# A change to a kernel

A Trainium2 kernel in raw Bass. Each change is traced through the code before it is run; then its result is given, and at the end why.

## The inputs

The reference program's inputs, by name, type and shape:

~~~text
L0_attn_x: float32 [16, 512, 128]
L0_attn_qkv_w: float32 [384, 128]
L0_attn_qkv_b: float32 [384]
L0_attn_proj_w: float32 [128, 128]
L0_attn_proj_b: float32 [128]
L0_ffn_router_w: float32 [160, 128]
L0_ffn_expert_bias: float32 [160]
L0_ffn_w_gate: float32 [160, 64, 128]
L0_ffn_w_down: float32 [160, 128, 64]
L0_ffn_w_gate_shared: float32 [64, 128]
L0_ffn_w_down_shared: float32 [128, 64]
L0_c: float32 [16, 128]
L0_wmod: float32 [128, 768]
~~~

## The kernel

This version passes the check below. Parts that the changes do not touch are left out, as marked.

~~~python
from contextlib import ExitStack
import concourse.bass as bass
import concourse.mybir as mybir
from concourse.alu_op_type import AluOpType as ALU
F32, BF16, I32, U32 = mybir.dt.float32, mybir.dt.bfloat16, mybir.dt.int32, mybir.dt.uint32
ACT = mybir.ActivationFunctionType
AX = mybir.AxisListType
P = 128
NB, S, D = 16, 512, 128
# ... lines 10 to 19 stand in the diff
K_RUNS = ((0, (0, 1, 2)), (3, (0, 1)), (5, (0,)))
EPS = 1e-5
SCALE = 1.0 / HD ** 0.5
NEG = -3.0e38
WROW = INTER + D
TAKEN = float(2 ** 18)
TILES = 8
# ... lines 27 to 33 stand in the diff
    def done(self, ins, name):
        assert self.names[self.k % len(self.names)] == name, (name, self.names[self.k % len(self.names)])
        self.k += 1
        ins.then_inc(self.sem, 1)
    def wait(self, eng, name, n):
        wait(eng, self.sem, n * len(self.names) + self.names.index(name) + 1)
def wait(eng, sem, value):
    if value > 0:
        eng.wait_ge(sem, value)
def merge(*streams):
    timed = []
    for order, (steps, start, end, *lag) in enumerate(streams):
        share = (end - start) / len(steps)
        for k, step in enumerate(steps):
            for j, (name, f) in enumerate(step.items()):
                at = start + share * (k + 0.5 + j * (lag[0] if lag else 0.9) / max(len(step) - 1, 1))
                timed.append((at, order, k, j, {name: f}))
    return [t[-1] for t in sorted(timed, key=lambda t: t[:4])]
def run(eng_name, eng, steps):
    for step in steps:
        if eng_name in step:
            step[eng_name](eng)
def build(nc, x, wts, brow, wexp, wds, const, constb, restb, out):
    with ExitStack() as ctx:
        def sb(name, shape, dt=F32):
            return ctx.enter_context(nc.sbuf_tensor(name, shape, dt))
        def sem(name):
            return ctx.enter_context(nc.semaphore(name))
# ... lines 62 to 66 left out
        ends_d = nc.dram_tensor("page_ends", (1, NB * NE), F32, kind="Internal").ap()
        table_d = nc.dram_tensor("page_table", (PCOL * P,), I32, kind="Internal").ap()
        nw = wts.shape[1]
        w_all = sb("w_all", [P, nw])
        col = {}
        at = 0
# ... lines 73 to 83 left out
        ident = c_all[:, 2 * S:2 * S + P]
        iota_e = c_all[:, 2 * S + P:2 * S + P + NE]
        page_no = c_all[:, 2 * S + P + NE:2 * S + P + NE + PCOL]
# ... lines 87 to 96 stand in the diff
        mod = sb("mod", [P, 6, NB])
        gsign = sb("gsign", [P, 2, NB])
        gabs = sb("gabs", [P, 2, NB])
# ... lines 100 to 103 left out
        vh = sb("vh", [P, NB, S])
# ... lines 105 to 107 left out
        ke = sb("ke", [P, 2, 2, S], BF16)
        prob = sb("prob", [P, 20, S])
        v_ext = sb("v_ext", [P, NT, H, 32])
        stat = sb("stat", [P, NT, 6])
# ... lines 112 to 124 stand in the diff
        rmax_T = sb("rmax_T", [64, 3 * P], BF16)
        oT = sb("oT", [P, 2, S])
# ... lines 127 to 136 left out
        h2 = sb("h2", [P, NT, D])
# ... lines 138 to 153 left out
        junk = on_att[:, :, :].rearrange("p a t -> p (a t)").bitcast(BF16)[:, 0:TOPK * NE] \
            .rearrange("p (k e) -> p k e", k=TOPK)
        page_bc = sb("page_bc", [P, 2, NE])
        rows = sb("rows", [1, 2, 2, NE])
        filled = sb("filled", [1, NE], BF16)
        fill = sb("fill", [1, NE])
# ... lines 160 to 162 left out
        endp = sb("endp", [1, 2, NE])
        curd = sb("curd", [1, NE])
        bank = [ctx.enter_context(nc.psum_tensor(f"bank{i}", [P, 512], F32)) for i in range(8)]
        MX, ST, PV, MA, MB = bank[0:2], bank[2:5], bank[5], bank[6], bank[7]
        s_const, s_x, s_zero, s_set, s_zfill, s_rest = (
            sem(n) for n in ("s_const", "s_x", "s_zero", "s_set", "s_zfill", "s_rest"))
        s_modd, s_modp, s_moda = sem("s_modd"), sem("s_modp"), sem("s_moda")
        s_eb, s_ebd = sem("s_eb"), sem("s_ebd")
        pre_d = Events(sem("pre_d"), ["stats", "aggr", "var", "xn", "q_a", "q_b", "q", "k_a", "k_b", "k"])
        pre_g = Events(sem("pre_g"), ["rstd", "q_rest", "q_3", "k_rest", "k_3"])
        pre_a = Events(sem("pre_a"), ["hT", "q_1", "q_2", "k_1", "v", "k_2"])
        pre_p = Events(sem("pre_p"), ["T", "q_a", "q_b", "k_a", "k_b", "v"])
        s_store = {"q": sem("s_store_q"), "k": sem("s_store_k")}
        s_mxp, s_mxd = sem("s_mxp"), sem("s_mxd")
        fin_d = Events(sem("fin_d"), ["m1", "rest", "m2", "m3"])
        s_finp, s_fina, s_mstore = sem("s_finp"), sem("s_fina"), sem("s_mstore")
        s_ldm = [sem(f"s_ldm{c}") for c in range(4)]
        s_lde = [sem(f"s_lde{c}") for c in range(4)]
        s_exp, s_exa = sem("s_exp"), sem("s_exa")
        s_pv, s_ov, s_ot, s_rd, s_on, s_vx = (sem(n) for n in ("s_pv", "s_ov", "s_ot", "s_rd", "s_on", "s_vx"))
        post_p = Events(sem("post_p"), ["onT", "proj", "attT", "h2T", "log0", "log1", "cnt", "bc", "z0", "z1", "h2"])
        post_a = Events(sem("post_a"), ["onT", "att", "h2T", "h2T_keep", "log0", "log1", "sig", "bc", "h2"])
        post_d = Events(sem("post_d"), ["x1", "stats", "aggr", "var", "xn", "v8", "i8", "cut", "chosen",
                                        "w1", "w2", "w3", "w4", "w5", "total", "newp_i", "newp", "endp", "curd0", "jump", "filled", "fill",
                                        "curd1", "curd2", "open",
                                        "step0", "zs0", "place0", "pos0", "at0", "step1", "zs1", "place1", "pos1", "at1",
                                        "pos_s", "pos_all", "wts", "same"])
# ... lines 190 to 196 stand in the diff
        eb_left = logit[0:1, 2, :]
        def plain_rows(e, n):
            for w, d in enumerate((qd, kd)):
                e.dma_start(d[bass.ds(n, 1), :, MAXROW:64].rearrange("o a r (g t) -> (r g) (o a) t", t=S),
                            rest_rows[:, w:w + 1, :].broadcast_to([P, 2, S])).then_inc(s_rest, 16)
        setup = [
            {"sp": lambda e: [
                e.dma_start(xr[:, 0:NT, :], x[0].rearrange("(t p) d -> p t d", p=P)).then_inc(s_x, 16),
                e.dma_start(w_all[:, :], wts).then_inc(s_const, 16),
# ... lines 206 to 209 left out
                e.dma_start(rest_rows[:, :, :].rearrange("p w t -> p (w t)"), restb).then_inc(s_const, 16),
# ... lines 211 to 214 left out
            {"pool": lambda e: [
# ... lines 216 to 218 left out
             "dve": lambda e: [
# ... lines 220 to 222 left out
                e.memset(fill[:, :], 0.0).then_inc(s_set, 1),
                e.memset(endp[:, 1, :], float(NE)).then_inc(s_set, 1),
                e.wait_ge(s_const, 96),
                e.tensor_scalar(rows[:, 0, 1, :], iota_e[0:1, :], float(P), float(P), ALU.mult, ALU.add).then_inc(s_set, 1),
# ... lines 227 to 240 left out
            {"dve": lambda e: [
# ... lines 242 to 249 left out
                e.scalar_tensor_tensor(out=mod[:, 2::3, :], in0=gsign[:, :, :], scalar=-1.0, in1=gabs[:, :, :],
                                       op0=ALU.add, op1=ALU.mult).then_inc(s_modd, 1),
                e.tensor_scalar(mod[:, 1::3, :], mod[:, 1::3, :], 1.0, None, ALU.add).then_inc(s_modd, 1),
                e.tensor_scalar(bpv[:, :], MA[:, 6 * NB:6 * NB + 1], col["bp"], None, ALU.add).then_inc(s_modd, 1),
                e.wait_ge(s_modd, 10),
                e.tensor_scalar(ga_bp[:, :], mod[:, 2, :], bpv[:, 0:1], None, ALU.mult).then_inc(s_modd, 1),
                e.tensor_copy(eb_cut[0], eb_row[:, :]).then_inc(s_eb, 1),
                e.wait_ge(s_eb, 1),
                e.tensor_tensor(eb_left, eb_row[:, :], eb_cut[0], ALU.subtract).then_inc(s_eb, 1),
# ... lines 259 to 261 left out
                e.tensor_tensor(eb_cut[2], eb_left, eb_cut[1], ALU.subtract).then_inc(s_eb, 1)]},
# ... lines 263 to 273 left out
        def mcol(j, n):
            return mod[:, j, bass.ds(n, 1)]
        def x_loads(first, last):
            return [{"sp": lambda e: e.dma_start(
# ... lines 278 to 285 stand in the diff
            e.dma_start(dst, src).then_inc(s_zfill, 16)
# ... lines 287 to 293 stand in the diff
                if n < 4:
                    e.wait_ge(s_x, (16, 32, 48, 80)[n])
# ... lines 296 to 311 left out
            def norm(e, half):
                if half == 0:
                    pre_g.wait(e, "rstd", n)
# ... lines 315 to 320 left out
            def tr(e):
                pre_d.wait(e, "xn", n)
# ... lines 323 to 334 left out
            for w, prev in (("q", None), ("k", "q")):
# ... lines 336 to 374 left out
                def store(e, w=w):
                    pre_g.wait(e, w + "_3", n)
                    stacks = (qd if w == "q" else kd)[bass.ds(n, 1)].rearrange("o a r (g t) -> (o a) r g t", t=S)
                    for first, parts in (Q_RUNS if w == "q" else K_RUNS):
                        m = len(parts)
                        for par in range(2):
                            dst = stacks[par, first * 8:(first + m) * 8].rearrange("(s r) g t -> (r g) s t", s=m)
                            src = part[w][par * 64:(par + 1) * 64, parts[0]:parts[0] + (1 if w == "q" else m), :]
                            e.dma_start(dst, src.broadcast_to([64, m, S]) if w == "q" and m > 1 else src) \
                             .then_inc(s_store[w], 16)
# ... lines 385 to 402 left out
        UNITS = 10
# ... lines 404 to 409 left out
        def max_loads(n, quads):
            def load(e, c):
                if c == 0:
                    wait(e, s_rest, 32 * (n + 1))
                for w in "qk":
                    wait(e, s_store[w], 16 * 6 * (n + 1))
                wait(e, s_mxp, n * 4 * UNITS + (c - 1) * UNITS)
                e.dma_start(qm[:, c % 2, :, :].rearrange("p h t -> p (h t)"), stack(qd, n, c)).then_inc(s_ldm[c], 16)
                e.dma_start(km[:, c % 2, :, :].rearrange("p h t -> p (h t)"), stack(kd, n, c)).then_inc(s_ldm[c], 16)
            return [{"sp": lambda e, c=c: load(e, c)} for c in quads]
        def max_unit(n, g):
            c, u = divmod(g, UNITS)
            par = 1 - u % 2
            rows_ = slice(64 * par, 64 * par + 64)
# ... lines 424 to 431 left out
            def product(e, k):
                h, i, c0 = pieces[k]
# ... lines 434 to 472 left out
            def store(e):
                wait(e, s_fina, n + 1)
                for par in range(2):
                    dst = qd[bass.ds(n, 1), par].rearrange("o r t -> (o r) t")[MAXROW:MAXROW + 3, :]
                    e.dma_start(dst.rearrange("r (g t) -> g r t", t=P),
                                rmax_T[32 * par:32 * par + 32, :].rearrange("g (r t) -> g r t", t=P)) \
                     .then_inc(s_mstore, 16)
# ... lines 480 to 486 left out
        def exp_loads(n, quads):
            def load(e, c):
                wait(e, s_mstore, 32 * (n + 1))
                wait(e, s_exp, n * 4 * UNITS + (c - 1) * UNITS)
                e.dma_start(qe[:, c % 2, :, :].rearrange("p h t -> p (h t)"), stack(qd, n, c)).then_inc(s_lde[c], 16)
                e.dma_start(ke[:, c % 2, :, :].rearrange("p h t -> p (h t)"), stack(kd, n, c)).then_inc(s_lde[c], 16)
            return [{"sp": lambda e, c=c: load(e, c)} for c in quads]
        def exp_unit(n, g):
            c, u = divmod(g, UNITS)
            par = u % 2
            rows_ = slice(64 * par, 64 * par + 64)
# ... lines 498 to 503 left out
            def product(e, k):
                h, j, c0 = pieces[k]
# ... lines 506 to 540 left out
        def attend(q):
# ... lines 542 to 550 left out
            def product(e, j):
# ... lines 552 to 555 left out
                for g in range(4):
                    u, c0 = exp_place(g // 2, g % 2, j)
# ... lines 558 to 586 left out
        def core(i):
# ... lines 588 to 592 left out
            split, turn, keep, store = max_end(nm) if nm is not None else (None,) * 4
# ... lines 594 to 619 left out
            return steps
        def scatter(e, n, t, k):
# ... lines 622 to 632 stand in the diff
            return a[:, :, :].rearrange("p t (o k) -> p t o k", o=1).broadcast_to([P, NT, TOPK, TOPK])
        def post(n):
            steps = []
            P_, A_, D_, G_ = post_p, post_a, post_d, post_g
            def on_turn(e):
                e.wait_ge(s_on, 4 * (n + 1))
                A_.wait(e, "h2", n - 1)
# ... lines 640 to 732 left out
            def cut(e, half):
# ... lines 734 to 743 left out
            def count(e):
                D_.wait(e, "chosen", n)
                for t in range(NT):
                    last = e.matmul(MB[0:1, 0:NE], onesb[:, 0:1], chosen[:, t, :], start=(t == 0), stop=(t == NT - 1))
                P_.done(last, "cnt")
# ... lines 749 to 767 left out
            now, then = n % 2, (n + 1) % 2
            paging = (
# ... lines 770 to 772 left out
                ("endp", lambda e: e.tensor_tensor_scan(endp[:, now, :], newp[:, :], zero_row[:, :],
                                                        endp[:, then, NE - 1:NE], ALU.add, ALU.add)),
# ... lines 775 to 778 left out
                ("fill", lambda e: e.scalar_tensor_tensor(out=fill[:, :], in0=newp[:, :], scalar=-float(P),
                                                          in1=total[:, :], op0=ALU.mult, op1=ALU.add)),
                ("curd1", lambda e: e.scalar_tensor_tensor(out=curd[:, :], in0=endp[:, now, :], scalar=float(P),
                                                           in1=rows[:, now, 1, :], op0=ALU.mult, op1=ALU.subtract)),
# ... lines 783 to 794 stand in the diff
                    wait(e, s_ends, 16 * n)
                    D_.wait(e, "curd1", n - 1)
# ... lines 797 to 799 left out
            def spread(e):
# ... lines 801 to 803 left out
            def spread_keep(e):
                P_.wait(e, "bc", n)
# ... lines 806 to 817 stand in the diff
                        A_.wait(e, "bc", n)
                    else:
# ... lines 820 to 827 left out
                def where(e, half=half):
                    z = MB[:, 0:2 * NE].rearrange("p (t k) -> p t k", k=NE)
                    wide = [page_bc[:, a:a + 1, :].broadcast_to([P, 2, NE]) for a in range(2)]
                    P_.wait(e, f"z{half}", n)
                    A_.wait(e, "bc", n)
                    D_.done(e.scalar_tensor_tensor(out=step_p[:, :, :], in0=z, scalar=TAKEN, in1=wide[0],
                                                   op0=ALU.is_ge, op1=ALU.mult), f"step{half}")
                    if half == 1:
                        D_.wait(e, "at0", n)
                    D_.done(e.tensor_tensor(place[:, :, :], z, wide[1], ALU.add), f"zs{half}")
                    D_.wait(e, f"zs{half}", n)
                    D_.done(e.tensor_tensor(place[:, :, :], place[:, :, :], step_p[:, :, :], ALU.add), f"place{half}")
# ... lines 840 to 888 left out
        def scatters(n):
            return [{"pool": lambda e, t=t, k=k: scatter(e, n, t, k)} for t in range(NT) for k in range(TOPK)]
        s_gbd, s_gbp, s_gba = (sem(n) for n in ("s_gbd", "s_gbp", "s_gba"))
        s_shu, s_sha, s_shw, s_shd, s_shx = (sem(n) for n in ("s_shu", "s_sha", "s_shw", "s_shd", "s_shx"))
# ... lines 893 to 898 left out
        def gate_step(q):
            def dg(e):
# ... lines 901 to 903 left out
                else:
                    e.wait_ge(s_gbp, q)
# ... lines 906 to 908 left out
            def mm(e):
                if q == 0:
                    pre_a.wait(e, "v", NB - 1)
# ... lines 912 to 914 left out
                e.matmul(MA[:, :], ones_sq, hT[:, :], start=True, stop=True).then_inc(s_gbp, 1)
            def take(e):
                if q == 0:
                    e.wait_ge(s_mxp, NB * 4 * UNITS)
                e.wait_ge(s_gbp, q + 1)
                half, at = divmod(4 * q, 8)
                e.activation(gb_half[half][:, at:at + 4, :].rearrange("p a d -> p (a d)"), MA[:, :],
                             ACT.Identity).then_inc(s_gba, 1)
# ... lines 923 to 950 stand in the diff
                        last = e.tensor_tensor(wds_g[b][rows_, :], wds_sb[rows_, :], gb(2 * m + half)[rows_, :], ALU.mult)
                    last.then_inc(s_shw, 1)
# ... lines 953 to 975 stand in the diff
            if i >= -1:
                streams.append((core(i), 0.0, 0.98, 0.95))
            if 0 <= i < NB:
                streams.append((exp_loads(i, (0,)), 0.03, 0.03))
                streams.append((exp_loads(i, (1,)), 0.28, 0.28))
                streams.append((exp_loads(i, (2,)), 0.53, 0.53))
                streams.append((exp_loads(i, (3,)), 0.78, 0.78))
            if i <= 0:
# ... lines 984 to 990 stand in the diff
            if i < NB - 2:
                streams.append((pre(i + 2), 0.02, 0.90, 0.6))
# ... lines 993 to 998 stand in the diff
                streams.append((post(i - 1)[:HALF], 0.53, 0.98, 0.6))
            if 3 <= i <= NB:
                streams.append((scatters(i - 3)[SHARE:], 0.0, 0.44))
# ... lines 1002 to 1013 stand in the diff
        h_g = [ke[:, 0, i, :].bitcast(F32) for i in range(2)]
        y_sb = v_ext[:, :, :, :].rearrange("p t h d -> p (t h d)").rearrange("p (g j d) -> p g j d", g=4, j=GRP)
        y8 = vh[:, :, :].rearrange("p n t -> p (n t)").rearrange("p (i k d) -> p i k d", i=TILES, k=TOPK)
        o_sb = oT[:, :, :].rearrange("p a t -> p (a t)").rearrange("p (i d) -> p i d", d=D)
        s_wl = [sem(f"s_wl{g}") for g in range(DEEP)]
        s_xl = [sem(f"s_xl{g}") for g in range(DEEP)]
# ... lines 1020 to 1079 stand in the diff
            e.wait_ge(s_YD, G + 1)
            e.wait_ge(s_YA, G + 1)
            e.dma_start(b_rows(results, G), y_sb[:, G % 4, :, :].rearrange("p j d -> p (j d)")).then_inc(s_ys[G % 4], 16)
        def b_step(G):
# ... lines 1084 to 1089 stand in the diff
                                       x_in[:, G % DEEP, q, :], ident)
                last.then_inc(s_T, 1)
            def xt(e):
                e.wait_ge(s_T, G + 1)
                wait(e, s_G, G - 1)
                if G < SWITCH:
                    e.tensor_copy(x_T[G % 2], TX[G % 2][:, :]).then_inc(s_XT, 1)
                else:
                    e.wait_ge(s_XT, G)
# ... lines 1099 to 1105 stand in the diff
                    last = e.matmul(GT[G % 2][half:half + 64, (j // 2) * P:(j // 2 + 1) * P],
                                    w_in[:, G % DEEP, j, 0:INTER], x_T[G % 2][:, j * P:(j + 1) * P],
                                    start=True, stop=True)
                last.then_inc(s_G, 1)
            def silu(e, G=G - 1):
                e.wait_ge(s_G, G + 1)
                wait(e, s_Y, G - 1)
                e.activation(h_g[G % 2], GT[G % 2][:, 0:2 * P], ACT.Silu).then_inc(s_H, 1)
            def down(e, G=G - 2):
                e.wait_ge(s_H, G + 1)
                wait(e, s_YD, G - 1)
                wait(e, s_YA, G - 1)
                for j in range(GRP):
                    half = 64 * (j % 2)
                    last = e.matmul(YP[G % 2][j % 2][:, (j // 2) * D:(j // 2 + 1) * D],
                                    h_g[G % 2][half:half + 64, (j // 2) * P:(j // 2 + 1) * P],
                                    w_in[half:half + 64, G % DEEP, j, INTER:WROW], start=True, stop=True)
                last.then_inc(s_Y, 1)
            def y_out(e, par, s_mine, G=G - 2):
                e.wait_ge(s_Y, G + 1)
                wait(e, s_ys[G % 4], 16 * (G // 4))
                dst = y_sb[:, G % 4, par::2, :]
                src = YP[G % 2][par][:, 0:2 * D].rearrange("p (j d) -> p j d", d=D)
                if par == 0 and G < SWITCH:
                    e.tensor_copy(dst, src).then_inc(s_mine, 1)
                else:
                    wait(e, s_mine, G)
                    e.activation(dst, src, ACT.Identity).then_inc(s_mine, 1)
# ... lines 1134 to 1146 left out
                    for name, fs in (("pe", pe), ("dve", dve), ("act", act)) if fs}
        s_gt = [sem(f"s_gt{i}") for i in range(TILES)]
# ... lines 1149 to 1156 stand in the diff
            for t in range(NT):
                i, T = (n * NT + t) % TILES, n * NT + t
                sum_d.wait(e, "sum", T - TILES)
# ... lines 1160 to 1164 left out
        def combine(e, T):
            n, t, i = T // NT, T % NT, T % TILES
            weights = wts_all[:, bass.ds(n, 1), t * TOPK:(t + 1) * TOPK].rearrange("p o (k c) -> p (o k) c", c=1)
            e.wait_ge(s_gt[i], 16 * TOPK * (T // TILES + 1))
# ... lines 1169 to 1171 left out
            sum_d.done(e.tensor_reduce(o_sb[:, i, :], y8[:, i, :, :].rearrange("p k d -> p d k"), AX.X, ALU.add), "sum")
            sum_d.wait(e, "sum", T)
# ... lines 1174 to 1181 left out
        def spread_rows(e):
            t = [buf.rearrange("p (n k) -> p n k", k=NT * TOPK).bitcast(I32)
                 for buf in (rest[:, :], rot_a[:, :], rot_b[:, :])]
            p_ = pos_all[:, :, :].bitcast(I32)
            e.wait_ge(s_shd, NB // 2)
            e.tensor_scalar(t[0], p_, 9, 9, ALU.logical_shift_right, ALU.logical_shift_left).then_inc(s_pos, 1)
            e.tensor_scalar(t[1], p_, 127, 2, ALU.bitwise_and, ALU.logical_shift_left).then_inc(s_pos, 1)
            e.tensor_scalar(t[2], p_, 7, 3, ALU.logical_shift_right, ALU.bitwise_and).then_inc(s_pos, 1)
            e.wait_ge(s_pos, 3)
# ... lines 1191 to 1234 stand in the diff
        block.sync(program("sp"))
        block.gpsimd(program("pool"))
# ... lines 1237 to 1239 left out
def kernel(L0_attn_x, L0_attn_qkv_w, L0_attn_qkv_b, L0_attn_proj_w, L0_attn_proj_b, L0_ffn_router_w,
# ... lines 1241 to 1248 left out
    h2, par, d = np.arange(8), np.arange(2), np.arange(HD)
# ... lines 1250 to 1253 left out
    wts = np.concatenate([
# ... lines 1255 to 1258 left out
    wexp = np.concatenate([wg, np.concatenate([wd, wd], axis=1)], axis=2).reshape(NE * P, WROW)
    freqs = (1.0 / 10000.0 ** (np.arange(HD // 2, dtype=np.float32) / np.float32(HD // 2))).astype(np.float32)
    angle = np.arange(S, dtype=np.float32)[:, None] * freqs[None, :]
# ... lines 1262 to 1268 stand in the diff
    late = np.where(np.arange(P // 2)[:, None] > np.arange(P)[None, :], -1e9, 0.0)
    cut = P // 2 + P * np.arange(NT)
    at = np.arange(S)
# ... lines 1272 to 1287 left out
~~~

## The check

Each version is built for the chip and then run in the instruction-level simulator with its race detector on. The run must end, and the outputs must be finite and agree with the reference within bounds. A version can fail by a data race, a semaphore race, a deadlock, NaN or inf, wrong values, a read of memory that it has not written, or a refusal by the build. The simulator fills memory that was never written with NaN and refuses most reads of bytes that still belong to an earlier tile. The race detector takes semaphore waits and drains, with what follows from them, as order. Queue order serves between TensorE's matmuls and transposes, except in the row-tile case below; on another engine it does not order a compute instruction's write after an earlier compute instruction's read, whatever the distance. It also counts as data races, when nothing orders them, two engines on one PSUM bank and 32-partition quadrant, reads included; two matmuls from different row tiles of one tiling mode into one bank and quadrant; and two Pool instructions in which different Q7 cores both read or both write the same 16 partitions, the cores being counted from each operand's start partition. A wait on an engine's compute instruction covers its earlier compute instructions. Most reads of SBUF or PSUM bytes last written under another tensor's name are refused, padding included.

## Change 1, to the kernel above

~~~diff
--- before.py
+++ after.py
@@ -10,10 +10,14 @@
 NT = S // P
 H, HD = 16, 8
 NE, TOPK, INTER = 160, 8, 64
-NPAGE = NE + NB * S * TOPK // P
 GRP = 4
-NGRP = NPAGE // GRP
-PCOL = -(-NPAGE // P)
+LATE = 14
+SPAN = S * TOPK // P
+NPAGE1 = NE + LATE * SPAN
+NPAGE = 2 * NE + NB * SPAN
+NGRP1, NGRP = NPAGE1 // GRP, NPAGE // GRP
+PCOL1 = -(-LATE * SPAN // P)
+PCOL = PCOL1 - (-(NB - LATE) * SPAN // P)
 SLOTS = 8
 MAXROW = 48
 Q_RUNS = ((0, (0, 0, 0)), (3, (1, 1)), (5, (2,)))
@@ -27,7 +31,7 @@
 DEEP = 8
 AHEAD = 4
 SWITCH = 56
-PUTS = 68
+PUTS = 70
 class Events:
     def __init__(self, sem, names):
         self.sem, self.names, self.k = sem, names, 0
@@ -87,10 +91,12 @@
         cb_all = sb("cb_all", [P, 10 * P], BF16)
         identb, upper, onesb, pick_lo, pick_hi, late = (cb_all[:, i * P:(i + 1) * P] for i in range(6))
         mask_w = cb_all[:, 6 * P:10 * P]
-        masked = sb("masked", [P, 2, S], BF16)
+        shelf = sb("shelf", [P, 10, S], BF16)
+        part = {"q": shelf[:, 0:3, :], "k": shelf[:, 3:6, :]}
+        masked, rest_rows = shelf[:, 6:8, :], shelf[:, 8:10, :]
+        work = sb("work", [P, 6, S])
         ones_row = sb("ones_row", [1, P])
         zero_row = sb("zero_row", [1, NE])
-        rest_rows = sb("rest_rows", [P, 2, S], BF16)
         mhalf = sb("mhalf", [P, NT])
         silu_c = sb("silu_c", [P, NB])
         sig_c = sb("sig_c", [P, NB])
@@ -112,13 +118,8 @@
         mv = sb("mv", [P, NT, 2])
         var = sb("var", [P, NT])
         rstd = sb("rstd", [P, NT])
-        xn = sb("xn", [P, NT, D])
-        hT = sb("hT", [P, S])
-        rot_a = sb("rot_a", [P, S])
-        rot_b = sb("rot_b", [P, S])
-        full = sb("full", [P, S])
-        rest = sb("rest", [P, S])
-        part = {"q": sb("q_part", [P, 3, S], BF16), "k": sb("k_part", [P, 3, S], BF16)}
+        xn = work[:, 0, :].rearrange("p (t d) -> p t d", d=D)
+        hT, rest, full, rot_a, rot_b = (work[:, k, :] for k in range(1, 6))
         rmax = sb("rmax", [P, 2, 8, NT])
         rmax_rest = sb("rmax_rest", [P, 64])
         rmax_part = sb("rmax_part", [P, 3, 64], BF16)
@@ -190,7 +191,8 @@
         post_g = Events(sem("post_g"), ["rstd", "hit", "four", "two", "wts"])
         s_scat = sem("s_scat")
         s_ends = sem("s_ends")
-        s_tab, s_tabd, s_pos = sem("s_tab"), sem("s_tabd"), sem("s_pos")
+        s_tab, s_tabd, s_pos = [sem("s_tab1"), sem("s_tab2")], [sem("s_tabd1"), sem("s_tabd2")], sem("s_pos")
+        s_new = sem("s_new")
         SETDONE = 7
         eb_all = logit[0:1, 0:2, :].rearrange("p t k -> p (t k)").bitcast(BF16)[:, 0:3 * NE]
         eb_cut = [eb_all[:, k * NE:(k + 1) * NE] for k in range(3)]
@@ -278,8 +280,14 @@
                 xr[:, first * NT:last * NT, :].rearrange("p (n t) d -> p n t d", t=NT),
                 x[first:last].rearrange("n (t p) d -> p n t d", p=P)).then_inc(s_x, 16)}]
         ZG = 4
-        Z0 = (NE // GRP + S * TOPK // P // GRP) // ZG
-        ZN = S * TOPK // P // GRP // ZG
+        ZN = SPAN // GRP // ZG
+        Z0 = NE // GRP // ZG + ZN
+        Z1 = NPAGE1 // GRP // ZG
+        Z2 = (NPAGE - NPAGE1) // GRP // ZG
+        def second(n):
+            return Z2 * min(n, LATE) // LATE
+        def zeros(n):
+            return Z0 + ZN * n + second(n) if n < LATE else Z1 + Z2
         def clear(e, z):
             dst = pages[bass.ds(z * (ZG * GRP * P), ZG * GRP * P), :].rearrange("(b p r) c -> p b (r c)", b=ZG, p=P)
             src = free_rows[:, :, :].rearrange("p (o r) c -> p o (r c)", o=1).broadcast_to([P, ZG, GRP * D])
@@ -287,7 +295,9 @@
         def first_clears():
             return [{"sp": lambda e, z=z: [e.wait_ge(s_set, SETDONE), clear(e, z)]} for z in range(Z0)]
         def clears(n):
-            return [{"sp": lambda e, z=z: clear(e, n * ZN + (Z0 - ZN + z))} for z in range(ZN)]
+            own = range(Z0 + ZN * (n - 1), Z0 + ZN * n) if n < LATE else range(0)
+            return [{"sp": lambda e, z=z: clear(e, z)}
+                    for z in [*own, *range(Z1 + second(n - 1), Z1 + second(n))]]
         def pre(n):
             steps = []
             def ln(e):
@@ -622,11 +632,14 @@
             if t == 0 and k == 0:
                 post_d.wait(e, "pos_s", n)
                 post_a.wait(e, "h2", n)
-                wait(e, s_zfill, 16 * (Z0 + ZN * n))
+                wait(e, s_zfill, 16 * zeros(n))
             e.indirect_dma_start(
                 out=pages, in_=h2[:, t, :], in_offset=None,
                 out_offset=bass.IndirectOffsetOnAxis(ap=pos_s[:, t * TOPK + k:t * TOPK + k + 1], axis=0),
             ).then_inc(s_scat, 16)
+        def ends_store(e, n):
+            post_d.wait(e, "endp", n)
+            e.dma_start(ends_d[:, bass.ds(n * NE, NE)], endp[:, n % 2, :]).then_inc(s_ends, 16)
         def over_rank(a):
             return a[:, :, :].rearrange("p t (k o) -> p t k o", o=1).broadcast_to([P, NT, TOPK, TOPK])
         def over_place(a):
@@ -783,12 +796,22 @@
                 ("curd2", lambda e: e.scalar_tensor_tensor(out=curd[:, :], in0=newp[:, :], scalar=0.0, in1=curd[:, :],
                                                            op0=ALU.is_gt, op1=ALU.mult)),
                 ("open", lambda e: e.tensor_tensor(rows[:, then, 1, :], rows[:, now, 1, :], curd[:, :], ALU.add)))
+            def restart(e):
+                D_.wait(e, "open", n - 1)
+                e.wait_ge(s_ends, 16 * n)
+                e.memset(fill[:, :], 0.0).then_inc(s_new, 1)
+                e.memset(endp[:, then, :], float(NPAGE1 + NE)).then_inc(s_new, 1)
+                e.tensor_scalar(rows[:, now, 1, :], iota_e[0:1, :], float(P), float((NPAGE1 + 1) * P), ALU.mult, ALU.add) \
+                 .then_inc(s_new, 1)
+                e.wait_ge(s_new, 3)
             def page_op(e, k):
                 name, f = paging[k]
                 if k == 0:
                     P_.wait(e, "cnt", n)
                     if n == 0:
                         e.wait_ge(s_set, SETDONE)
+                    if n == LATE:
+                        restart(e)
                 elif name != "filled":
                     D_.wait(e, paging[k - 1][0], n)
                 if name == "endp":
@@ -806,12 +829,10 @@
                 D_.wait(e, "place1", n - 1)
                 A_.done(e.activation(page_bc[:, :, :].rearrange("p a k -> p (a k)"), MB[:, 0:2 * NE],
                                      ACT.Identity), "bc")
-            def ends_store(e):
-                D_.wait(e, "endp", n)
-                e.dma_start(ends_d[:, bass.ds(n * NE, NE)], endp[:, now, :]).then_inc(s_ends, 16)
             for k in range(0, len(paging), 3):
                 steps.append({"dve": lambda e, k=k: [page_op(e, kk) for kk in range(k, min(k + 3, len(paging)))]})
-            steps.append({"pe": spread, "act": spread_keep, "sp": ends_store})
+            steps.append({"pe": spread, "act": spread_keep, "sp": lambda e: ends_store(e, n)} if n < NB - 1 else
+                         {"pe": spread, "act": spread_keep})
             for half in range(2):
                 def rank(e, half=half):
                     if half == 0:
@@ -923,28 +944,30 @@
             return {"dve": dg, "pe": mm, "act": take}
         hs = [rot_a, rot_b]
         wds_g = [full[:, 0:D], full[:, D:2 * D]]
-        SH_UP, SH_DOWN = bank[0:2], [bank[2:4], [bank[4], bank[6]]]
+        SH_UP, SH_DOWN = bank[5], [bank[6], bank[5]]
         def shared():
             up_steps, down_steps = [], []
             for m in range(NB // 2):
                 b = m % 2
                 def up(e, m=m, b=b):
                     if m == 0:
-                        e.wait_ge(s_fina, NB)
+                        e.wait_ge(s_on, 4 * NB)
                         e.wait_ge(s_gba, 4)
+                        e.wait_ge(s_tabd[0], TABDONE[0])
                     post_a.wait(e, "h2T_keep", 2 * m + 1)
-                    wait(e, s_sha, m - 1)
+                    wait(e, s_shx, 2 * m)
                     for half in range(2):
-                        last = e.matmul(SH_UP[b][64 * half:64 * half + 64, :], col["wgs"], vh[:, 2 * m + half, :],
+                        last = e.matmul(SH_UP[64 * half:64 * half + 64, :], col["wgs"], vh[:, 2 * m + half, :],
                                         start=True, stop=True)
                     last.then_inc(s_shu, 1)
                 def act(e, m=m, b=b):
                     e.wait_ge(s_shu, m + 1)
                     wait(e, s_shd, m - 1)
-                    e.activation(hs[b][:, :], SH_UP[b][:, :], ACT.Silu).then_inc(s_sha, 1)
+                    e.activation(hs[b][:, :], SH_UP[:, :], ACT.Silu).then_inc(s_sha, 1)
                 def scale(e, m=m, b=b):
                     if m == 0:
                         e.wait_ge(s_gba, 4)
+                        e.wait_ge(s_tabd[0], TABDONE[0])
                     wait(e, s_shd, m - 1)
                     for half in range(2):
                         rows_ = slice(64 * half, 64 * half + 64)
@@ -953,23 +976,21 @@
                 def down(e, m=m, b=b):
                     e.wait_ge(s_sha, m + 1)
                     e.wait_ge(s_shw, m + 1)
-                    wait(e, s_shx, 2 * (m - 1))
                     for t in range(NT):
                         for half in range(2):
                             rows_ = slice(64 * half, 64 * half + 64)
-                            last = e.matmul(SH_DOWN[b][half][:, t * D:(t + 1) * D], hs[b][rows_, t * P:(t + 1) * P],
+                            last = e.matmul(SH_DOWN[half][:, t * D:(t + 1) * D], hs[b][rows_, t * P:(t + 1) * P],
                                             wds_g[b][rows_, :], start=True, stop=True)
                     last.then_inc(s_shd, 1)
                 def add(e, m=m, b=b):
                     e.wait_ge(s_shd, m + 1)
                     for half in range(2):
                         e.tensor_tensor(seq(2 * m + half), seq(2 * m + half),
-                                        SH_DOWN[b][half][:, :].rearrange("p (t d) -> p t d", d=D), ALU.add) \
+                                        SH_DOWN[half][:, :].rearrange("p (t d) -> p t d", d=D), ALU.add) \
                          .then_inc(s_shx, 1)
                 up_steps.append({"pe": up, "act": act, "dve": scale})
                 down_steps.append({"pe": down, "dve": add})
-            return [up_steps[0]] + [st for m in range(1, NB // 2) for st in (up_steps[m], down_steps[m - 1])] \
-                + [down_steps[-1]]
+            return [st for m in range(NB // 2) for st in (up_steps[m], down_steps[m])]
         HALF, SHARE = 17, 18
         def turn_a(i):
             streams = []
@@ -984,7 +1005,7 @@
                 streams.append((first_clears()[(0, 1, 5)[i + 2]:(1, 5, Z0)[i + 2]], 0.2, 0.9))
                 if i > -2:
                     streams.append((x_loads(2, 4) if i == -1 else x_loads(4, 9) + x_loads(9, NB), 0.1, 0.6))
-            elif i < NB:
+            elif i <= LATE:
                 streams.append((clears(i), 0.3, 0.7))
             if -2 < i < NB - 2:
                 streams.append(([{"sp": lambda e: plain_rows(e, i + 2)}], 0.05, 0.05))
@@ -993,6 +1014,7 @@
                 streams.append((max_loads(i + 2, (0, 1)), 0.93, 0.96))
             if i == NB - 1:
                 streams.append(([gate_step(q) for q in range(4)], 0.05, 0.6))
+                streams.append((table(0), 0.55, 0.9))
             if 2 <= i <= NB:
                 streams.append((post(i - 2)[HALF:], 0.0, 0.46, 0.6))
             if 1 <= i < NB:
@@ -1002,12 +1024,11 @@
             if 2 <= i < NB:
                 streams.append((scatters(i - 2)[:SHARE], 0.54, 0.99))
             return merge(*streams)
-        small = sb("small", [P, 4, PCOL])
-        tab = part["q"][0:1, :, :].rearrange("p a t -> p (a t)").bitcast(I32)[:, 0:PCOL * P]
+        small = sb("small", [P, 3, PCOL])
+        tab = ke[0:1, 1, :, :].rearrange("p a t -> p (a t)").bitcast(I32)
         table_i = sb("table_i", [P, PCOL], I32)
+        ends_bc = shelf[:, :, :].rearrange("p a t -> p (a t)").bitcast(F32)
         arena = prob[:, :, :].rearrange("p a b -> p (a b)")
-        ends_bc = arena[:, 0:NB * NE]
-        ends_junk = arena[:, NB * NE:4 * NB * NE].bitcast(BF16).rearrange("p (c e) -> p c e", c=PCOL)
         w_in = arena[:, 0:DEEP * GRP * WROW].rearrange("p (g j w) -> p g j w", g=DEEP, j=GRP)
         x_in = arena[:, DEEP * GRP * WROW:DEEP * GRP * (WROW + D)].rearrange("p (g q c) -> p g q c", g=DEEP, q=GRP)
         x_T = [qe[:, i, :, :].rearrange("p h t -> p (h t)").bitcast(F32) for i in range(2)]
@@ -1020,60 +1041,97 @@
         s_ys = [sem(f"s_ys{g}") for g in range(4)]
         s_T, s_XT, s_G, s_H, s_Y, s_YD, s_YA = (sem(n) for n in ("s_T", "s_XT", "s_G", "s_H", "s_Y", "s_YD", "s_YA"))
         LAST = NB - 1
-        table = [
-            {"sp": lambda e: [
-                e.wait_ge(s_ends, 16 * NB),
-                wait(e, s_pv, 4 * NB),
-                e.dma_start(ends_bc, ends_d[0, :].partition_broadcast(P)).then_inc(s_tab, 16)]},
-            {"dve": lambda e: [
-                e.wait_ge(s_tab, 16),
-                post_d.wait(e, "wts", LAST),
-                [e.tensor_scalar(ends_junk[:, c, :], ends_bc, page_no[:, c:c + 1], 0.0, ALU.is_le, ALU.add,
-                                 accum_out=small[:, 0, c:c + 1]) for c in range(PCOL)],
-                [e.tensor_scalar(junk[:, c, 0:NB], ends_bc.rearrange("p (n k) -> p n k", k=NE)[:, :, NE - 1],
-                                 page_no[:, c:c + 1], 0.0, ALU.is_le, ALU.add,
-                                 accum_out=small[:, 1, c:c + 1]) for c in range(PCOL)][-1].then_inc(s_tabd, 1),
-                e.wait_ge(s_tabd, 1),
-                e.scalar_tensor_tensor(out=small[:, 2, :], in0=small[:, 1, :], scalar=-float(NE), in1=small[:, 0, :],
-                                       op0=ALU.mult, op1=ALU.add).then_inc(s_tabd, 1),
-                e.tensor_scalar(small[:, 3, :], page_no, float(NE), None, ALU.is_lt).then_inc(s_tabd, 1),
-                e.wait_ge(s_tabd, 3),
-                e.tensor_tensor(small[:, 0, :], page_no, small[:, 2, :], ALU.subtract).then_inc(s_tabd, 1),
-                e.wait_ge(s_tabd, 4),
-                e.tensor_tensor(small[:, 0, :], small[:, 0, :], small[:, 3, :], ALU.mult).then_inc(s_tabd, 1),
-                e.wait_ge(s_tabd, 5),
-                e.tensor_tensor(small[:, 0, :], small[:, 0, :], small[:, 2, :], ALU.add).then_inc(s_tabd, 1),
-                e.wait_ge(s_tabd, 6),
-                e.tensor_scalar(table_i[:, :], small[:, 0, :], float(P), float((NE - 1) * P), ALU.mult, ALU.min)
-                 .then_inc(s_tabd, 1)]},
-            {"sp": lambda e: [
-                e.wait_ge(s_tabd, 7),
-                e.dma_start(table_d.rearrange("(c p) -> p c", p=P), table_i[:, :],
-                            allow_slow_non_contiguous=True).then_inc(s_tab, 16),
-                e.wait_ge(s_tab, 32),
-                e.dma_start(tab[:, :], table_d.rearrange("(o c) -> o c", o=1)).then_inc(s_tab, 16),
-                e.wait_ge(s_tab, 48)]},
-        ]
-        TX, GT, YP = bank[0:2], bank[2:4], [bank[4:6], bank[6:8]]
+        SETS = ((0, LATE, 0, PCOL1), (LATE, NB, PCOL1, PCOL))
+        TABDONE = [2 * (last - first) + 2 for _, _, first, last in SETS]
+        def table(k):
+            n0, n1, c0, c1 = SETS[k]
+            ends, done = ends_bc[:, n0 * NE:n1 * NE], s_tabd[k]
+            if k == 0:
+                ends_junk, last_junk = work[:, 3:6, :], work[:, 2, :]
+            else:
+                ends_junk, last_junk = work[:, 0:1, :], work[:, 1, :]
+            ends_junk = ends_junk.rearrange("p a t -> p (a t)").bitcast(BF16)[:, 0:(n1 - n0) * NE]
+            last_junk = last_junk.bitcast(BF16).rearrange("p (c n) -> p c n", n=2 * NB)[:, :, 0:n1 - n0]
+            def load(e):
+                if k == 0:
+                    e.wait_ge(s_mxd, NB * 4 * UNITS)
+                    e.wait_ge(s_rest, 32 * NB)
+                    for w in "qk":
+                        e.wait_ge(s_store[w], 16 * 6 * NB)
+                else:
+                    ends_store(e, NB - 1)
+                e.wait_ge(s_ends, 16 * n1)
+                e.dma_start(ends, ends_d[0, n0 * NE:n1 * NE].partition_broadcast(P)).then_inc(s_tab[k], 16)
+            def count(e, c):
+                if c == c0:
+                    e.wait_ge(s_tab[k], 16)
+                    if k == 0:
+                        pre_a.wait(e, "k_2", NB - 1)
+                        pre_g.wait(e, "k_3", NB - 1)
+                    else:
+                        e.wait_ge(s_gbp, 4)
+                wait(e, done, 2 * (c - c0))
+                e.tensor_scalar(ends_junk, ends, page_no[:, c:c + 1], 0.0, ALU.is_le, ALU.add,
+                                accum_out=small[:, 0, c:c + 1]).then_inc(done, 1)
+                e.tensor_scalar(last_junk[:, c - c0, :], ends.rearrange("p (n k) -> p n k", k=NE)[:, :, NE - 1],
+                                page_no[:, c:c + 1], 0.0, ALU.is_le, ALU.add,
+                                accum_out=small[:, 1, c:c + 1]).then_inc(done, 1)
+            def expert(e):
+                e.wait_ge(done, 2 * (c1 - c0))
+                e.scalar_tensor_tensor(out=small[:, 2, c0:c1], in0=small[:, 1, c0:c1], scalar=-float(NE),
+                                       in1=small[:, 0, c0:c1], op0=ALU.mult, op1=ALU.add).then_inc(done, 1)
+                e.wait_ge(done, 2 * (c1 - c0) + 1)
+                e.tensor_scalar(table_i[:, c0:c1], small[:, 2, c0:c1], float(P), float((NE - 1) * P), ALU.mult, ALU.min) \
+                 .then_inc(done, 1)
+            def store(e):
+                e.wait_ge(done, TABDONE[k])
+                e.dma_start(table_d[c0 * P:c1 * P].rearrange("(c p) -> p c", p=P), table_i[:, c0:c1],
+                            allow_slow_non_contiguous=True).then_inc(s_tab[k], 16)
+            return [{"sp": load}] + [{"dve": lambda e, c=c: count(e, c)} for c in range(c0, c1)] \
+                + [{"dve": expert, "sp": store}]
+        def table_in(e, k):
+            n0, n1, c0, _ = SETS[k]
+            e.wait_ge(s_tab[k], 32)
+            e.dma_start(tab[:, n0 * SPAN:n1 * SPAN], table_d[c0 * P:c0 * P + (n1 - n0) * SPAN].rearrange("(o c) -> o c", o=1)) \
+             .then_inc(s_tab[k], 16)
+        TX = bank[0:2]
+        GT = [bank[2][:, 2 * P * b:2 * P * (b + 1)] for b in range(2)]
+        YP = [[bank[3 + par][:, 2 * D * b:2 * D * (b + 1)] for par in range(2)] for b in range(2)]
         def b_rows(d, G):
             return d[bass.ds(G * GRP * P, GRP * P), :].rearrange("(p q) d -> p (q d)", q=GRP)
+        def entry(G):
+            if G < NE // GRP or NGRP1 <= G < NGRP1 + NE // GRP:
+                return None
+            return G * GRP - NE if G < NGRP1 else G * GRP - 2 * NE
+        def weights_in(G):
+            return 16 * sum(1 if entry(g) is None else GRP for g in range(G % DEEP, G + 1, DEEP))
         def b_load(e, k):
-            _, wrow = nc.values_load_multi_w_load_instructions(
-                tab[0:1, bass.ds(k * 4 * GRP, 4 * GRP)], engines=[mybir.EngineType.SP],
-                min_val=0, max_val=(NE - 1) * P,
-                skip_runtime_bounds_check_because="every entry is a count, at least 0, and cut at the last expert")
+            at = entry(4 * k)
+            if at is not None:
+                _, wrow = nc.values_load_multi_w_load_instructions(
+                    tab[0:1, bass.ds(at, 4 * GRP)], engines=[mybir.EngineType.SP],
+                    min_val=0, max_val=(NE - 1) * P,
+                    skip_runtime_bounds_check_because="every entry is a count, at least 0, and cut at the last expert")
             for g in range(4):
                 G = 4 * k + g
                 wait(e, s_Y, G - DEEP + 1)
                 if G >= DEEP:
                     e.wait_ge(s_xl[(G - AHEAD) % DEEP], 16 * ((G - AHEAD) // DEEP + 1))
-                for j in range(GRP):
-                    e.dma_start(w_in[:, G % DEEP, j, :], wexp[bass.ds(wrow[g * GRP + j], P), :]) \
+                if at is None:
+                    first = (G if G < NGRP1 else G - NGRP1) * GRP * P
+                    e.dma_start(w_in[:, G % DEEP, :, :],
+                                wexp[first:first + GRP * P, :].rearrange("(j p) w -> p j w", p=P)) \
                      .then_inc(s_wl[G % DEEP], 16)
+                else:
+                    for j in range(GRP):
+                        e.dma_start(w_in[:, G % DEEP, j, :], wexp[bass.ds(wrow[g * GRP + j], P), :]) \
+                         .then_inc(s_wl[G % DEEP], 16)
                 if G >= DEEP:
                     rows_in(e, G)
         def rows_in(e, G):
             wait(e, s_T, G - DEEP + 1)
+            if G == NGRP1:
+                e.wait_ge(s_scat, 16 * NT * TOPK * NB)
             e.dma_start(x_in[:, G % DEEP, :, :].rearrange("p q c -> p (q c)"), b_rows(pages, G)) \
              .then_inc(s_xl[G % DEEP], 16)
         def y_store(e, G):
@@ -1084,6 +1142,8 @@
             pe, dve, act = [], [], []
             def tr(e):
                 e.wait_ge(s_xl[G % DEEP], 16 * (G // DEEP + 1))
+                if G == 0:
+                    e.wait_ge(s_fina, NB)
                 wait(e, s_XT, G - 1)
                 for q in range(GRP):
                     last = e.transpose(TX[G % 2][:, :].rearrange("d (p q) -> d q p", q=GRP)[:, q, :],
@@ -1099,7 +1159,7 @@
                     e.activation(x_T[G % 2], TX[G % 2][:, :], ACT.Identity).then_inc(s_XT, 1)
             def gate(e, G=G - 1):
                 e.wait_ge(s_XT, G + 1)
-                e.wait_ge(s_wl[G % DEEP], 16 * GRP * (G // DEEP + 1))
+                e.wait_ge(s_wl[G % DEEP], weights_in(G))
                 wait(e, s_H, G - 1)
                 for j in range(GRP):
                     half = 64 * (j % 2)
@@ -1149,8 +1209,9 @@
         s_o = [sem(f"s_o{i}") for i in range(TILES)]
         sum_d = Events(sem("sum_d"), ["mul", "sum", "gate", "fin"])
         def gathers(e, n):
-            ready = NE // GRP // 4 + 2 * (n + 1)
+            ready = (NE // GRP if n < LATE else 2 * NE // GRP) // 4 + SPAN // GRP // 4 * (n + 1)
             if n == 0:
+                e.wait_ge(s_shu, NB // 2)
                 e.wait_ge(s_pos, 5)
             for g in range(4):
                 e.wait_ge(s_ys[g], 16 * ready)
@@ -1191,44 +1252,59 @@
             e.tensor_tensor(t[0], t[0], t[1], ALU.add).then_inc(s_pos, 1)
             e.wait_ge(s_pos, 4)
             e.tensor_tensor(p_, t[0], t[2], ALU.add).then_inc(s_pos, 1)
+        EARLY, SPREAD = 30, 42
         def experts(e, name):
             if name == "sp":
+                e.wait_ge(s_pv, 4 * NB)
                 for k in range(DEEP // 4):
                     b_load(e, k)
-                e.wait_ge(s_scat, 16 * NT * TOPK * NB)
+                e.wait_ge(s_scat, 16 * NT * TOPK * LATE)
                 for G in range(DEEP):
                     rows_in(e, G)
+                table_in(e, 0)
                 stored = 0
                 for k in range(DEEP // 4, NGRP // 4):
+                    if k == 6:
+                        run(name, e, table(1)[:1])
+                    if k == NE // GRP // 4:
+                        e.wait_ge(s_tab[0], 48)
+                    if k == 20:
+                        run(name, e, table(1)[1:])
+                        table_in(e, 1)
+                        e.wait_ge(s_tab[1], 48)
                     b_load(e, k)
-                    while PUTS + 7 * stored // 2 < 4 * (k + 1):
+                    while PUTS + 4 * stored < 4 * (k + 1) and stored < NB * NT:
                         put(e, stored)
                         stored += 1
                 for T in range(stored, NB * NT):
                     put(e, T)
                 for i in range(TILES):
                     e.wait_ge(s_o[i], 16 * NB * NT // TILES)
-            if name == "dve":
-                post_g.wait(e, "wts", LAST)
-                spread_rows(e)
             if name == "pool":
-                e.wait_ge(s_shu, NB // 2)
                 for n in range(NB):
                     gathers(e, n)
             if name in ("pe", "dve", "act"):
-                for G in range(NGRP + 3):
+                for G in range(EARLY, NGRP + 3):
                     run(name, e, [b_step(G)])
+                    if G == SPREAD and name == "dve":
+                        post_g.wait(e, "wts", LAST)
+                        spread_rows(e)
+                    if G == SWITCH + 2:
+                        run(name, e, table(1) if name == "dve" else [])
             if name == "dve":
                 for T in range(NB * NT):
                     combine(e, T)
+        def tail():
+            sh = shared()
+            return merge((post(NB - 1), 0.0, 0.62, 0.6), (scatters(NB - 2), 0.0, 0.55), (scatters(NB - 1), 0.63, 1.0),
+                         (sh[:-2], 0.04, 0.85), (sh[-2:], 0.86, 0.98),
+                         ([b_step(G) for G in range(EARLY)], 0.02, 1.0, 0.0))
         def program(name):
             def f(e):
                 run(name, e, setup)
                 for i in range(-2, NB + 1):
                     run(name, e, turn_a(i))
-                run(name, e, merge((post(NB - 1), 0.0, 1.0, 0.6), (scatters(NB - 2), 0.0, 0.8)))
-                run(name, e, scatters(NB - 1))
-                run(name, e, merge((table, 0.0, 0.3), (shared(), 0.0, 1.0)))
+                run(name, e, tail())
                 experts(e, name)
             return f
         block = ctx.enter_context(nc.Block())
@@ -1262,7 +1338,8 @@
     dd = order % HD
     cos = np.cos(angle).astype(np.float32).T[dd % (HD // 2)]
     sin = np.sin(angle).astype(np.float32).T[dd % (HD // 2)] * np.where(dd < HD // 2, -1.0, 1.0)[:, None]
-    page_no = np.arange(PCOL)[None, :] * P + np.arange(P)[:, None]
+    column = np.arange(PCOL)
+    page_no = np.where(column < PCOL1, NE + column * P, NPAGE1 + NE + (column - PCOL1) * P)[None, :] + np.arange(P)[:, None]
     const = np.concatenate([cos, sin, np.eye(P), np.tile(np.arange(NE), (P, 1)), page_no], axis=1).astype(np.float32)
     r, c = np.arange(P)[:, None], np.arange(P)[None, :]
     pick_lo = np.tile(np.eye(P // 2, P), (2, 1))
~~~

### Trace

1. Hunks in order.
- Constants: `LATE=14`, `SPAN=32`, `NPAGE1=608`, `NPAGE=832`, `NGRP1=152`, `NGRP=208`, `PCOL1=4`, `PCOL=5`; `PUTS=70`.
- `shelf` [P,10,S] bf16 holds `part`, `masked`, `rest_rows`; `work` [P,6,S] holds `xn,hT,rest,full,rot_a,rot_b`.
- `s_tab`, `s_tabd` become pairs; new `s_new`.
- Clears: `ZN,Z0,Z1,Z2`, `second`, `zeros`; `s_zfill`.
- `ends_store` moves out; `restart` at n=14 writes `fill`, `endp`, `rows`.
- `shared`: `SH_UP=bank[5]`, `SH_DOWN=[bank[6],bank[5]]`; waits on `s_on`, `s_tabd[0]`, `s_shx`.
- `turn_a`: clears to i=14; `table(0)` at i=15.
- `small`, `tab` (on `ke`), `ends_bc` (on `shelf`); `table(k)`, `table_in`.
- `TX=bank[0:2]`; `GT[0]`, `GT[1]` are column halves of bank 2; `YP[b][par]` column halves of banks 3, 4.
- `entry`, `weights_in`, `b_load`, `rows_in`, `tr`, `gate`, `gathers`.
- `experts`, `tail`: `b_step(0..29)` merged with `post(15)`, scatters and `shared`; host `page_no`.

2. Clear counts. `ZN=32//4//4=2`, `Z0=10+2=12`, `Z1=38`, `Z2=224//16=14`, `second(n)=min(n,14)`. `clears(n)` for 1≤n≤13 issues own blocks 12+2(n−1), +1, and block 38+n−1: three DMAs. `clears(14)` issues block 51 only. Total 12+39+1=52=`Z1+Z2`, covering blocks 0..51, each 16 pages, 832 pages. `zeros(1)=15`, `zeros(13)=51`, `zeros(14)=52` match the running totals. Could later clears fill an earlier count on `s_zfill`? `scatter(n)` starts in turn n+2, when `clears(n+1)` and part of `clears(n+2)` can already be issued, so `16*zeros(n)` could be reached by mixed completions unless another wait of SP orders these clears behind the counted ones; lines 287 to 293 show no such wait in `clears`. This is a possible semaphore race, of a shape the change only extends from two to three DMAs per turn; it is kept as a lesser suspect.

3. `restart` at n=14: now=0, then=1. It waits `open` of 13 and `s_ends>=224`. `endp[:,1]` was read by `ends_store(13)`, the 14th store, covered by 16·14=224. `rows[:,0,1,:]` was written by `open` of 13 (then=0), which is waited. `fill` was read in post 13 before `open`. The three writes end in `wait_ge(s_new,3)`. The TensorE reader of `rows[:,0]` in `spread` of post 12 lies in omitted lines 801 to 803. The visible part closes.

4. Table shapes. Set 0: `ends` is 14·160=2240 fp32 out of `shelf`'s 2560; `ends_junk` needs 2240 bf16 out of 3·512·2=3072. `last_junk` is 1024 bf16 as [32,32]. Set 1: 320 bf16 in 1024. `TABDONE=[10,4]`: count gives 2·4=8, `expert` adds 2; set 1 gives 2+2. `tab` is 2·512 bf16 = 512 int32; entries run to 16·32=512. `entry(40)=0`, `entry(151)=444`, `entry(192)=448`, `entry(207)=508`. `load` for set 0 overwrites `shelf` after `s_mxd`, `s_rest>=512`, `s_store>=1536`; whether `masked` has later readers is in omitted lines. Sizes and counts agree.

5. `weights_in`: slot 0 sees G=0,8,…,32 with one DMA each, so `weights_in(32)=80`; G=40 adds four DMAs, 144. This equals the increments of `b_load`. `ready` for n=0 is 12 (groups to 47, pages 160+32=192); n=15 gives 20+32=52=208/4. These close by arithmetic.

6. `shared` banks. `up(m)` waits `s_shx>=2m`, so both adds of m−1 have read banks 6 and 5. `act` reads bank 5 after `s_shu`; `down` waits `s_sha>=m+1` before writing bank 5 again. `down` half 0 goes to bank 6, half 1 to bank 5, so the two row tiles use different banks. `up(0)` waits `s_on>=64` for PV (bank 5) and `s_gba>=4` for MA (bank 6). Does `post(15)`, now concurrent, use MA? Those lines (640 to 732) are omitted; no claim is made.

7. Bank 2, `GT`. Before the change `GT[0]` and `GT[1]` were banks 2 and 3. Now `GT[0]=bank[2][:,0:256]`, `GT[1]=bank[2][:,256:512]`. `gate(G)` writes `GT[G%2][half:half+64,…]` with half 0 and 64, so all four quadrants. `silu(G)` reads `GT[G%2][:,0:2*P]` on ScalarE, all four quadrants.
- `gate(0)`: waits `s_XT>=1`, `s_wl[0]>=16`; increments `s_G` to 1.
- `silu(0)`: waits `s_G>=1`; `wait(e,s_Y,-1)` emits nothing; reads bank 2.
- `gate(1)`: waits `s_XT>=2`, `s_wl[1]>=16`; `wait(e,s_H,0)` emits nothing; writes bank 2 columns 256..511.

Does another wait order `gate(1)` after `silu(0)`? `s_XT>=2` comes from `xt(1)` on VectorE (G<56), which waits `s_T>=2` and `wait(s_G,0)`, nothing from ScalarE. `tr(1)`, `tr(2)` wait `s_xl`, `s_XT`. `down(0)` waits `s_H>=1`, which would cover it only if it stood before `gate(1)` on TensorE. Both belong to `b_step(2)` (`gate` G−1, `down` G−2); their order is built in omitted lines 1134 to 1146, definition order being `tr`, `gate`, `down`. The explicit `wait(e,s_H,G-1)` covers `silu(G-2)` only, the distance for two separate banks. In the other direction `silu(0)` waits only `s_G>=1`. By the printed waits the pair is unordered. The Trainium skill, "PSUM — Partial Sum Buffer", states that a different address in the same bank and quadrant still collides, and the check counts two engines on one bank and quadrant as a race. By the printed waits the same holds at G=20: `gate(G)` against `silu(G-1)`.

8. Banks 3 and 4, `YP`. `YP[0][par]` and `YP[1][par]` are columns 0..255 and 256..511 of bank 3+par. `down(1)` waits `s_H>=2`, `wait(s_YD,0)`, `wait(s_YA,0)`, the last two emitting nothing, and writes all 128 partitions of both banks. `y_out(0,par=0)` reads bank 3 on VectorE after `s_Y>=1`. Could queue order close this one? `s_H>=2` is ScalarE's `silu(1)`, whose waits `s_G>=2` and `wait(s_Y,0)` reach VectorE only through `xt(1)`, issued in `b_step(1)`, before `y_out(0)` in `b_step(2)`. `tr(3)` and `gate(2)` wait `s_XT>=2` and `>=3`; `xt(2)` is in `b_step(2)`, and the VectorE order with `y_out(0)` is omitted. By the waits named here, step 7 would close with `down` before `gate` in the omitted order, and step 8 with `gate` before `down` and `y_out` before `xt`; no printed wait gives either. `down(G)` waits for `y_out(G-2)` only, leaving a second unordered bank pair.

9. Deadlock in `tail`. `tr(0)` needs `rows_in(0)` on SP, which follows `s_pv>=64` and `s_scat>=16·32·14`, met by scatters 0..13, finished in turn 16. SP's part of `tail` precedes `experts`; `ends_store(15)` was removed from it, so SP does not wait on `endp` there. At k=6 (G=24) SP waits `endp` of 15, scheduled before time 0.62, while `b_step(24)` sits near 0.82. `y_store` placement and other lines of `post` are omitted. `puts` start at 4(k+1)>70, after `spread_rows` at G=42. At k=20 SP waits `s_tabd[1]>=4`, given by VectorE at G=58, whose loads are already issued. No cycle appears in the printed lines. `wait_ge(s_scat,16·32·14)` shares its semaphore with `scatters(14)`; unless other waits order these after the counted increments, it is a possible semaphore race at the start of `experts`.

10. Weighing. The bank sharing of steps 7 and 8 follows from printed waits and recurs on every group, starting at `gate(1)` against `silu(0)` early in `tail`, independent of timing. The `s_scat` wait of step 9 comes slightly earlier but is only possible; step 2 likewise. The forecast is a PSUM bank conflict on bank 2 reported as a data race, with a semaphore race as second candidate.

Verdict before the run: it fails with a data race (chance of passing: 7 in 100).

### Result

The version failed with a data race.

~~~text
PsumBankConflict: PSUM bank conflict (core 0): PE WRITE(bank3) and the earlier DVE READ(bank3) both use PSUM bank 3, partitions 0-31, and nothing orders them: the earlier instruction is DVE instruction #3532 and engine PE is only synchronized with DVE instructions through #3531.
Prior Instruction I-25682 : DVE TensorCopy wait:S[s_Y]>=2 out=[dt.float32@v_ext_set+512:[[2048, 128], [256, 2], [1, 128]]] in=[dt.float32@bank3_set+256:[[512, 128], [1, 256]]]  update:S[s_YD]++1
Current Instruction I-17080 :  PE Matmult wait:S[s_YA]>=1 out=[dt.float32@bank3_set:[[512, 128], [1, 128]]] in=[dt.float32@prob_set+1600:[[10240, 64], [1, 128]], dt.float32@ke_set:[[1024, 64], [1, 128]]] start_tensor_calc=True stop_tensor_calc=True tile_size=(64, 128) tile_position=(0, 0) 
~~~

## Why change 1 failed

Another version passed the same check. Against the failing version (the hunks that bear on the fault; one other is left out):

~~~diff
--- before.py
+++ after.py
@@ -1095,8 +1095,13 @@
             e.dma_start(tab[:, n0 * SPAN:n1 * SPAN], table_d[c0 * P:c0 * P + (n1 - n0) * SPAN].rearrange("(o c) -> o c", o=1)) \
              .then_inc(s_tab[k], 16)
         TX = bank[0:2]
-        GT = [bank[2][:, 2 * P * b:2 * P * (b + 1)] for b in range(2)]
-        YP = [[bank[3 + par][:, 2 * D * b:2 * D * (b + 1)] for par in range(2)] for b in range(2)]
+        EARLY, SPREAD = 30, 42
+        def gt(G):
+            return bank[5] if G > EARLY and G % 2 else bank[2]
+        def yp(G):
+            return bank[6:8] if G > EARLY and G % 2 else bank[3:5]
+        def same_banks(G):
+            return G - 1 if G <= EARLY else G - 2
         def b_rows(d, G):
             return d[bass.ds(G * GRP * P, GRP * P), :].rearrange("(p q) d -> p (q d)", q=GRP)
         def entry(G):
@@ -1160,24 +1165,31 @@
             def gate(e, G=G - 1):
                 e.wait_ge(s_XT, G + 1)
                 e.wait_ge(s_wl[G % DEEP], weights_in(G))
-                wait(e, s_H, G - 1)
+                if G == EARLY + 1:
+                    e.wait_ge(s_shx, NB)
+                else:
+                    wait(e, s_H, same_banks(G) + 1)
                 for j in range(GRP):
                     half = 64 * (j % 2)
-                    last = e.matmul(GT[G % 2][half:half + 64, (j // 2) * P:(j // 2 + 1) * P],
+                    last = e.matmul(gt(G)[half:half + 64, (j // 2) * P:(j // 2 + 1) * P],
                                     w_in[:, G % DEEP, j, 0:INTER], x_T[G % 2][:, j * P:(j + 1) * P],
                                     start=True, stop=True)
                 last.then_inc(s_G, 1)
             def silu(e, G=G - 1):
                 e.wait_ge(s_G, G + 1)
                 wait(e, s_Y, G - 1)
-                e.activation(h_g[G % 2], GT[G % 2][:, 0:2 * P], ACT.Silu).then_inc(s_H, 1)
+                e.activation(h_g[G % 2], gt(G)[:, 0:2 * P], ACT.Silu).then_inc(s_H, 1)
             def down(e, G=G - 2):
                 e.wait_ge(s_H, G + 1)
-                wait(e, s_YD, G - 1)
-                wait(e, s_YA, G - 1)
+                if G == EARLY + 1:
+                    e.wait_ge(s_shx, NB)
+                    post_a.wait(e, "h2", LAST)
+                else:
+                    wait(e, s_YD, same_banks(G) + 1)
+                    wait(e, s_YA, same_banks(G) + 1)
                 for j in range(GRP):
                     half = 64 * (j % 2)
-                    last = e.matmul(YP[G % 2][j % 2][:, (j // 2) * D:(j // 2 + 1) * D],
+                    last = e.matmul(yp(G)[j % 2][:, (j // 2) * D:(j // 2 + 1) * D],
                                     h_g[G % 2][half:half + 64, (j // 2) * P:(j // 2 + 1) * P],
                                     w_in[half:half + 64, G % DEEP, j, INTER:WROW], start=True, stop=True)
                 last.then_inc(s_Y, 1)
@@ -1185,7 +1197,7 @@
                 e.wait_ge(s_Y, G + 1)
                 wait(e, s_ys[G % 4], 16 * (G // 4))
                 dst = y_sb[:, G % 4, par::2, :]
-                src = YP[G % 2][par][:, 0:2 * D].rearrange("p (j d) -> p j d", d=D)
+                src = yp(G)[par][:, 0:2 * D].rearrange("p (j d) -> p j d", d=D)
                 if par == 0 and G < SWITCH:
                     e.tensor_copy(dst, src).then_inc(s_mine, 1)
                 else:
~~~

The message names one bank used by two engines. `YP = [[bank[3 + par][:, 2 * D * b:2 * D * (b + 1)] ...` puts both parities of G into bank 3 for `par == 0`. I-25682 is `y_out` of group 1: it waits `s_Y>=2` and reads `bank3_set+256`. I-17080 is the first matmul of `down` for group 2: `wait(e, s_YA, G - 1)` gives `s_YA>=1`, it writes columns 0 to 127 of bank 3, and `prob_set+1600` is 2·4·192+64, slot 2. Its `wait(e, s_YD, G - 1)` is `s_YD>=1`, which covers only group 0's copy. In the passing kernel these same waits sufficed because `YP = [bank[4:6], bank[6:8]]` gave each parity its own banks.

The rule stands in the message and in the Trainium skill, "PSUM — Partial Sum Buffer": two engines on one bank and quadrant collide even at different columns, with an error status and mostly wrong data for the reader, so a run on a chip would go wrong when the two overlap.

The repair cures it. For G ≤ `EARLY`, `same_banks(G) + 1` equals G, so `down(G)` waits for `y_out(G-1)`; later groups alternate between `bank[3:5]` and `bank[6:8]` through `yp(G)`. `gt(G)` and the new `s_H` wait treat bank 2 the same way.

The trace in hindsight. Step 8 decided it: `down(G)` waits only for `y_out(G-2)`. The reported pair is groups 2 and 1, one later than step 8's example; no run shows `down(1)` against `y_out(0)`, so step 10's "recurs on every group" is not borne out for that pair. Step 10's "starting at `gate(1)` against `silu(0)`" missed: bank 3 was reported first. Step 7 leaned on the left-out order inside `b_step`; the repair rewrites those `GT` lines too, but no run shows that conflict. Step 9's "scatters 0..13, finished in turn 16" holds for the issue: turn 16 issues the last of them, `scatters(13)[SHARE:]`; no printed line shows when they complete. The `s_zfill` and `s_scat` suspects of steps 2 and 9 are not touched by the printed hunks of the passing version, and no message names them. Steps 3, 4, 6 and 9 left parts to omitted lines.

To carry over. When two double-buffered matmul outputs are folded into column halves of one PSUM bank, check that each TensorE write waits for the ScalarE or VectorE read of the group just before it, since a wait two groups back was sized for separate banks.
